# A change to a kernel

A Trainium2 kernel in raw Bass for eight cores. Each change is traced through the code before it is run; then its result is given, and at the end why.

## The inputs

The reference program's inputs, by name, type and shape, before any split over the cores:

~~~text
L0_attn_x: float32 [16, 256, 256]
L0_attn_Wq: float32 [256, 2048]
L0_attn_bq: float32 [2048]
L0_attn_Wk: float32 [256, 128]
L0_attn_bk: float32 [128]
L0_attn_Wv: float32 [256, 128]
L0_attn_bv: float32 [128]
L0_attn_Wo: float32 [2048, 256]
L0_attn_bo: float32 [256]
L0_ffn_SU_ug: float32 [256]
L0_ffn_SU_dp: float32 [1024]
L0_ffn_Wscale_ug: float32 [2048]
L0_ffn_Wscale_dp: float32 [256]
L0_ffn_W_up: float32 [1024, 256]
L0_ffn_W_gate: float32 [1024, 256]
L0_ffn_W_down: float32 [256, 1024]
L1_attn_Wqkv: float32 [256, 768]
L1_attn_Wo: float32 [256, 256]
L1_ffn_W_up: float32 [1024, 256]
L1_ffn_W_gate: float32 [1024, 256]
L1_ffn_W_down: float32 [256, 1024]
L2_attn_Wc: float32 [256, 64]
L2_attn_bc: float32 [64]
L2_attn_Wcq: float32 [64, 256]
L2_attn_bcq: float32 [256]
L2_attn_Wqr: float32 [64, 128]
L2_attn_bqr: float32 [128]
L2_attn_Wckv: float32 [256, 64]
L2_attn_bckv: float32 [64]
L2_attn_Wck: float32 [64, 256]
L2_attn_bck: float32 [256]
L2_attn_Wkr: float32 [256, 128]
L2_attn_bkr: float32 [128]
L2_attn_Wv: float32 [64, 256]
L2_attn_bv: float32 [256]
L2_attn_Wo: float32 [256, 256]
L2_attn_bo: float32 [256]
L2_ffn_w1: float32 [704, 256]
L2_ffn_w2: float32 [704, 256]
L2_ffn_w3: float32 [256, 704]
L3_attn_wq: float32 [256, 256]
L3_attn_wk: float32 [64, 256]
L3_attn_wv: float32 [64, 256]
L3_attn_wo: float32 [256, 256]
L3_ffn_lut: float32 [16]
L3_ffn_gate_idx: int32 [688, 256]
L3_ffn_up_idx: int32 [688, 256]
L3_ffn_down_idx: int32 [256, 688]
~~~

## The kernel

This version passes the check below. Parts that the changes do not touch are left out, as marked.

~~~python
from contextlib import ExitStack
from dataclasses import dataclass, field
from typing import Callable
import numpy as np
import concourse.bass as bass
import concourse.mybir as mybir
from concourse.alu_op_type import AluOpType as ALU
F32 = mybir.dt.float32
F32R = mybir.dt.float32r
BF16 = mybir.dt.bfloat16
I32 = mybir.dt.int32
U8 = mybir.dt.uint8
ACT = mybir.ActivationFunctionType
AX = mybir.AxisListType
P = 128
# ... lines 16 to 19 left out
DIM = 256
# ... lines 21 to 48 left out
    def sb(self, name, shape, dt=F32):
        if self.room is not None:
            return self.room.take(*shape[1:], dt=dt, name=name)
        return self.ctx.enter_context(self.nc.sbuf_tensor(f"{self.name}_{name}", shape, dt))
    def sem(self, name):
        self.sems.append(self.pool.take(f"{self.name}_{name}"))
        return self.sems[-1]
class Region:
    def __init__(self, ap):
        self.ap, self.taken = ap, 0
    def take(self, *shape, dt=F32):
        size = int(np.prod(shape))
        view = self.ap[:, self.taken:self.taken + size]
        self.taken += size
        assert self.taken <= self.ap.shape[1], (self.taken, self.ap.shape)
# ... lines 64 to 68 left out
        return view.rearrange(f"p ({' '.join(axes)}) -> p {' '.join(axes)}", **dict(zip(axes, shape)))
# ... lines 70 to 90 left out
def bring(order, stage, steps, behind):
    taken = [(stage, step, k) for step, k in steps]
    for step in taken:
        order.remove(step)
    at = order.index(behind) + 1
    order[at:at] = taken
def perform(nc, stages, order):
    def play(steps):
        for stage, step, k in order:
            if step in steps[stage]:
                steps[stage][step](k)
# ... lines 102 to 136 left out
class SplitWeights(Preparation):
    def __init__(self, nc, m, name, pieces, plain=(), ring=2, after=None, raw=None, within=None, start=0):
        self.nc, self.pieces, self.plain, self.RING, self.after, self.within, self.start = nc, pieces, plain, ring, after, within, start
        widest = max(int(np.prod(source.shape[1:])) for source, _, _ in pieces)
        self.raw = m.sb(f"{name}_raw", [P, self.RING, widest]) if raw is None else raw
        self.loaded = [m.sem(f"{name}_loaded{i}") for i in range(self.RING)]
        self.plain_loaded = m.sem(f"{name}_plain_loaded")
        self.hi_done, self.lo_done = m.sem(f"{name}_hi_done"), m.sem(f"{name}_lo_done")
    def raw_of(self, i):
        chunks, outputs = self.pieces[i][0].shape[1:]
        return self.raw[:, i % self.RING, 0:chunks * outputs].rearrange("p (a b) -> p a b", b=outputs)
    def load(self, sp, i):
        if i >= self.RING:
            sp.wait_ge(self.lo_done, i + 1 - self.RING)
        sp.dma_start(self.raw_of(i), self.pieces[i][0]).then_inc(self.loaded[i % self.RING], 16)
# ... lines 152 to 157 left out
    def round_hi(self, act, i):
        if i == 0 and self.after is not None:
            self.after(act)
        act.wait_ge(self.loaded[i % self.RING], 16 * (i // self.RING + 1))
# ... lines 162 to 187 left out
class OpeningWeights(SplitWeights):
    def __init__(self, nc, m, name, pieces, raws, transfers, biases):
        self.nc, self.pieces, self.raws, self.transfers, self.plain, self.after = nc, pieces, raws, transfers, [biases], None
        self.loaded = [m.sem(f"{name}_loaded{n}") for n in range(len(transfers))]
        self.transfer_of = {piece: n for n, (_, _, of) in enumerate(transfers) for piece in of}
# ... lines 193 to 196 left out
    def load(self, eng, n):
        target, source, _ = self.transfers[n]
        eng.dma_start(target, source).then_inc(self.loaded[n], 16)
    def round_hi(self, act, i):
        act.wait_ge(self.loaded[self.transfer_of[i]], 16)
        self.nc.scalar.copy(self.pieces[i][1], self.raw_of(i)).then_inc(self.hi_done, 1)
class AbsoluteSums(Preparation):
    RING = 3
    def __init__(self, m, name, matrices, raw, sums, after):
        self.halves, self.raw, self.sums, self.after = [], raw, sums, after
# ... lines 207 to 209 left out
        self.loaded = [m.sem(f"{name}_loaded{i}") for i in range(self.RING)]
# ... lines 211 to 215 left out
    def load(self, sp):
        self.after(sp)
        for k, source in enumerate(self.halves):
            if k >= self.RING:
                sp.wait_ge(self.summed, k + 1 - self.RING)
            sp.dma_start(self.raw_of(k), source).then_inc(self.loaded[k % self.RING], 16)
    def vector(self, dve, slot, slots):
        first, within = 5, 18
        for k in share(slot - first, within, len(self.halves)) if first <= slot < first + within else ():
            dve.wait_ge(self.loaded[k % self.RING], 16 * (k // self.RING + 1))
            dve.tensor_reduce(self.sums[:, k:k + 1], self.raw_of(k), AX.X, ALU.add,
                              apply_absolute_value=True).then_inc(self.summed, 1)
class TernaryScales(Preparation):
    def __init__(self, m, name, counts, sums, sums_ready, scales, halves, total):
        self.counts, self.sums, self.sums_ready, self.scales, self.halves, self.total = counts, sums, sums_ready, scales, halves, total
        self.ones = m.sb(f"{name}_ones", [P, P])
        self.both = m.sb(f"{name}_both", [P, len(counts)])
        self.set_up, self.totalled, self.added = m.sem(f"{name}_set_up"), m.sem(f"{name}_totalled"), m.sem(f"{name}_added")
        self.scaled, self.halved = m.sem(f"{name}_scaled"), m.sem(f"{name}_halved")
    def tensor(self, pe, slot, slots):
        if slot == 1:
            self.sums_ready(pe)
            pe.wait_ge(self.set_up, 1)
            pe.matmul(self.total, self.ones[:], self.sums, start=True, stop=True).then_inc(self.totalled, 1)
    def vector(self, dve, slot, slots):
        if slot == 0:
            dve.memset(self.ones[:], 1.0).then_inc(self.set_up, 1)
        if slot == 2:
            dve.wait_ge(self.totalled, 1)
            by_matrix = self.total.rearrange("p (k two) -> p k two", two=2)
            dve.tensor_reduce(self.both[:], by_matrix, AX.X, ALU.add).then_inc(self.added, 1)
            dve.wait_ge(self.added, 1)
            for k, count in enumerate(self.counts):
                dve.tensor_scalar(self.scales[:, k:k + 1], self.both[:, k:k + 1], 1.0 / count, QUANT_EPS,
                                  ALU.mult, ALU.add).then_inc(self.scaled, 1)
            dve.wait_ge(self.scaled, len(self.counts))
            for sign, factor in enumerate((0.5, -0.5)):
                dve.tensor_scalar(self.halves[:, sign], self.scales, factor, None, ALU.mult).then_inc(self.halved, 1)
        if slot == slots - 1:
            dve.wait_ge(self.halved, 2)
class TernaryWeights(Preparation):
    RING = 2
    def __init__(self, m, name, matrices, raw, below, after):
        self.matrices, self.raw, self.below, self.after = matrices, raw, below, after
        self.loaded = [m.sem(f"{name}_loaded{i}") for i in range(self.RING)]
        self.compared, self.done = m.sem(f"{name}_compared"), m.sem(f"{name}_done")
        self.count = 2 * len(matrices)
    def columns(self, i):
        size = int(np.prod(self.matrices[i // 2][0].shape[1:])) // 2
        return size, slice(i % 2 * size, (i % 2 + 1) * size)
    def sync(self, sp, slot, slots):
        if slot == 0:
            self.after(sp)
        for i in share(slot, slots, self.count):
            size, columns = self.columns(i)
            if i >= self.RING:
                sp.wait_ge(self.done, i + 1 - self.RING)
            sp.dma_start(self.raw[:, i % self.RING, 0:size], flat(self.matrices[i // 2][0])[:, columns]).then_inc(
                self.loaded[i % self.RING], 16)
    def vector(self, dve, slot, slots):
        for i in share(slot, slots, self.count):
            _, ternary, half, minus_half = self.matrices[i // 2]
            size, columns = self.columns(i)
            raw, below = self.raw[:, i % self.RING, 0:size], self.below[:, i % self.RING, 0:size]
            dve.wait_ge(self.loaded[i % self.RING], 16 * (i // self.RING + 1))
            if i >= self.RING:
                dve.wait_ge(self.done, i + 1 - self.RING)
            dve.tensor_scalar(below, raw, minus_half, None, ALU.is_lt).then_inc(self.compared, 1)
            dve.wait_ge(self.compared, i + 1)
            dve.scalar_tensor_tensor(out=ternary[:, columns], in0=raw, scalar=half, in1=below, op0=ALU.is_gt,
                                     op1=ALU.subtract).then_inc(self.done, 1)
        if slot == slots - 1:
# ... lines 288 to 321 stand in the diff
        self.until = 0
    def begin(self, fraction):
        at, self.until = self.until, round(fraction * self.count)
# ... lines 325 to 357 stand in the diff
                       (self.xb, self.xa, 2), (x0, self.xb, 3))[k]
        if k in (2, 5, 6):
            dve.wait_ge(self.merged, 7 * c + k)
# ... lines 361 to 367 stand in the diff
            c, v = divmod(8 * c + v - self.LAG, 8)
# ... lines 369 to 392 stand in the diff
                pool.wait_ge(self.lut_loaded, 16)
# ... lines 394 to 404 stand in the diff
                pool.dma_start(self.chunks[c - 2][1], self.x0[c % 2]).then_inc(self.stored[c % 2], 16)
    def wait_stored(self, eng, chunks):
        for parity, stored in enumerate(self.stored):
            eng.wait_ge(stored, 16 * len(range(parity, chunks, 2)))
class LookUpSpan(Preparation):
    def __init__(self, look_up, at, until):
        self.look_up, self.at, self.until = look_up, at, until
    def due(self, slot, slots):
        return [divmod(self.at + n, 8) for n in share(slot, early(slots), self.until - self.at)] if slot < early(slots) else []
    def scalar(self, act, slot, slots):
        self.look_up.scalar(act, self.due(slot, slots))
    def vector(self, dve, slot, slots):
        self.look_up.vector(dve, self.due(slot, slots))
    def gpsimd(self, pool, slot, slots):
        self.look_up.gpsimd(pool, self.due(slot, slots))
class Beside:
    def __init__(self, *preparations):
        self.preparations = preparations
    def sync(self, sp, slot, slots):
        for p in self.preparations:
            p.sync(sp, slot, slots)
    def tensor(self, pe, slot, slots):
        for p in self.preparations:
            p.tensor(pe, slot, slots)
    def scalar(self, act, slot, slots):
        for p in self.preparations:
            p.scalar(act, slot, slots)
    def vector(self, dve, slot, slots):
        for p in self.preparations:
            p.vector(dve, slot, slots)
    def gpsimd(self, pool, slot, slots):
        for p in self.preparations:
            p.gpsimd(pool, slot, slots)
class Norm:
    def __init__(self, m, consts, x_all):
        self.z = m.sb("z", [P, 2, TILES, DIM])
        self.stats = m.sb("stats", [P, 2, TILES, 6])
        self.mean_var = m.sb("mean_var", [P, 2, TILES, 2])
        self.rstd = m.sb("rstd", [P, 2, TILES, 1])
        self.minus_half = consts["minus_half"]
        self.eps = consts["eps"]
        self.z_ready, self.var_eps_ready = m.sem("z_ready"), m.sem("var_eps_ready")
        self.measured = m.sem("measured")
        self.rstd_ready, self.y_ready = m.sem("rstd_ready"), m.sem("y_ready")
        self.x_all = x_all
    def add_and_measure(self, dve, n, sublayer_out, x_res, factor=None):
        par = n % 2
        wait(dve, self.y_ready, TILES, n, -TILES)
        if factor is None:
            dve.tensor_tensor(self.z[:, par], sublayer_out, x_res, ALU.add).then_inc(self.z_ready, 1)
        else:
            dve.scalar_tensor_tensor(out=self.z[:, par], in0=sublayer_out, scalar=factor, in1=x_res,
                                     op0=ALU.mult, op1=ALU.add).then_inc(self.z_ready, 1)
        dve.wait_ge(self.z_ready, n + 1)
        for t in range(TILES):
            dve.bn_stats(self.stats[:, par, t], self.z[:, par, t]).then_inc(self.measured, 1)
        dve.wait_ge(self.measured, 3 * TILES * n + TILES)
        for t in range(TILES):
            dve.bn_aggr(self.mean_var[:, par, t], self.stats[:, par, t]).then_inc(self.measured, 2)
    def invert_root(self, pool, n):
        par = n % 2
        pool.wait_ge(self.measured, 3 * TILES * (n + 1))
        rstd = self.rstd[:, par, :, 0]
        wait(pool, self.y_ready, TILES, n, -TILES)
        pool.tensor_tensor(rstd, self.mean_var[:, par, :, 1], self.eps, ALU.add).then_inc(self.var_eps_ready, 1)
        pool.wait_ge(self.var_eps_ready, n + 1)
        pool.tensor_tensor(rstd, rstd, self.minus_half, ALU.pow).then_inc(self.rstd_ready, 1)
    def normalise(self, dve, n):
        par = n % 2
        dve.wait_ge(self.rstd_ready, n + 1)
        for t in range(TILES):
            dve.tensor_scalar(self.x_all[:, n % SEQS, t], self.z[:, par, t], self.mean_var[:, par, t, 0:1], self.rstd[:, par, t],
# ... lines 477 to 479 left out
    def store(self, sp, n, target, stored):
        self.wait_y(sp, n)
        sp.dma_start(target, self.x_all[:, n % SEQS]).then_inc(stored, 16)
# ... lines 483 to 500 left out
def of_chunk(scale, m):
    return scale[:, m:m + 1] if scale.shape[1] > 1 else scale[:]
H_RING = 3
def ffn_stage(nc, m_, i, turned, norm, bank, handed_over, hidden, w, act_func, act_scale=None, mul_scale=None, down_scale=None,
              x_to=None, stored=None, beside=Beside(), hidden_ready=None, down_ready=None):
# ... lines 506 to 538 left out
    def sync(sp):
        def besides(n):
            beside.sync(sp, n, SLOTS)
        def store(b):
            if x_to is not None:
                norm.store(sp, first + b, x_to(b), stored)
                if b == SEQS - 1:
                    sp.wait_ge(stored, 16 * SEQS)
        return {"beside": besides, "normalise": store}
    def tensor(pe):
# ... lines 549 to 552 left out
        def hidden_sides(n):
# ... lines 554 to 561 left out
            for side, weights in enumerate((w["act"], w["mul"])):
# ... lines 563 to 585 left out
    def scalar(act):
        def x_split(b):
            turned.to_hi(act, nc, first - SEQS + b, bank(X_BANKS[b]))
        def activate(n):
            act.wait_ge(sides_ready, n + 1)
            wait(act, h32_ready, 1, n, -1)
            nc.scalar.activation(acted[:, n % 2], pH(n)[:, 0], act_func,
                                 scale=1.0 if act_scale is None else of_chunk(act_scale, n % M)).then_inc(acted_ready, 1)
# ... lines 594 to 600 left out
    def vector(dve):
        def x_split(b):
            turned.to_lo(dve, first - SEQS + b, bank(X_BANKS[b]))
        def multiply(n):
# ... lines 605 to 607 left out
            if mul_scale is None:
                step = dve.tensor_tensor(h32[:, n % 2], side, acted[:, n % 2], ALU.mult)
            else:
                step = dve.scalar_tensor_tensor(out=h32[:, n % 2], in0=side, scalar=of_chunk(mul_scale, n % M),
# ... lines 612 to 635 left out
class FoldSources:
    FACTORS = ("signs_in", "signs_hidden", "act_scale", "mul_scale", "down_scale")
    def __init__(self, m, arrays, prefix, raw_region, factors, H):
        self.raw, taken = {}, 0
        self.shape = {n: arrays[f"{prefix}_{n}"].shape[1:] for n in FFN_MATRICES}
        for n, shape in self.shape.items():
            size = int(np.prod(shape))
            self.raw[n] = raw_region[:, taken:taken + size]
            taken += size
# ... lines 645 to 647 left out
        self.factor = {n: self.factors[:, int(end - count):int(end)] for n, count, end in zip(self.FACTORS, counts, ends)}
        self.loaded = {n: m.sem(f"{prefix}_{n}_loaded") for n in FFN_MATRICES + ("factors", "H")}
        self.transfers = [("factors", self.factors[:], arrays[f"{prefix}_factors"]), ("H", self.H[:], arrays["hadamard"])]
        self.transfers += [(n, self.raw[n], flat(arrays[f"{prefix}_{n}"])) for n in FFN_MATRICES]
    def load(self, sp):
        for n, target, source in self.transfers:
            sp.dma_start(target, source).then_inc(self.loaded[n], 16)
    def wait(self, eng, n):
        eng.wait_ge(self.loaded[n], 16)
def fold_stage(nc, m_, sources, w, ring, ring_free):
    RING = len(ring)
    size = {n: int(np.prod(shape)) for n, shape in sources.shape.items()}
    one, two = m_.sb("one", [P, size["down"]]), m_.sb("two", [P, size["down"]])
    crossed = {"down": two, "act": one, "mul": two}
    factors_scaled, down_scaled, paired = m_.sem("factors_scaled"), m_.sem("down_scaled"), m_.sem("paired")
    folded, folded_hi, folded_lo = m_.sem("folded"), m_.sem("folded_hi"), m_.sem("folded_lo")
    signs = {"act": sources.factor["signs_in"], "mul": sources.factor["signs_in"], "down": sources.factor["signs_hidden"]}
    steps = []
    for n in ("down", "act", "mul"):
        chunks, outputs = sources.shape[n]
        for i in range(chunks):
            for first in range(0, outputs, 512):
                steps.append((n, i, first, min(512, outputs - first)))
    begins = {n: [s for s, step in enumerate(steps) if step[0] == n][0] for n in FFN_MATRICES}
    PAIRINGS = ("down1", "down2", "down4", "act", "mul")
    schedule = [("scale", "factors"), ("scale", "down")] + [("cross", n) for n in PAIRINGS] + [("fold", s) for s in range(len(steps))]
    def cross(eng, target, source, n, distance):
        pairs = dict(two=2, r=distance * sources.shape[n][1])
        to, of = target.rearrange("p (g two r) -> p g two r", **pairs), source.rearrange("p (g two r) -> p g two r", **pairs)
        eng.tensor_tensor(to[:, :, 0], of[:, :, 0], of[:, :, 1], ALU.add).then_inc(paired, 1)
        eng.tensor_tensor(to[:, :, 1], of[:, :, 0], of[:, :, 1], ALU.subtract).then_inc(paired, 1)
    def tensor(pe):
        def fold(s):
            n, i, first, count = steps[s]
            if s == 0:
                sources.wait(pe, "H")
            if s < RING:
                pe.wait_ge(*ring_free)
            else:
                pe.wait_ge(folded_lo, s + 1 - RING)
            if s == begins[n]:
                pe.wait_ge(paired, 2 * (PAIRINGS.index("down4" if n == "down" else n) + 1))
            at = i * sources.shape[n][1] + first
            pe.matmul(ring[s % RING][:, 0:count], sources.H[:], crossed[n][:, at:at + count], start=True, stop=True).then_inc(folded, 1)
        return {"fold": fold}
    def scalar(act):
        def fold(s):
            n, i, first, count = steps[s]
            if s == 0:
                act.wait_ge(factors_scaled, 3)
            act.wait_ge(folded, s + 1)
            nc.scalar.activation(w[n][:, HI, i, first:first + count], ring[s % RING][:, 0:count], ACT.Identity,
                                 scale=signs[n][:, i:i + 1]).then_inc(folded_hi, 1)
        return {"fold": fold}
    def vector(dve):
        def scale(what):
# ... lines 704 to 713 left out
            chunks, outputs = sources.shape["down"]
            by_output = dict(a=chunks, b=outputs)
            dve.tensor_tensor(one.rearrange("p (a b) -> p a b", **by_output), sources.raw["down"].rearrange("p (a b) -> p a b", **by_output),
                              sources.factor["down_scale"].unsqueeze(1).to_broadcast([P, chunks, outputs]), ALU.mult).then_inc(down_scaled, 1)
        def fold(s):
            n, i, first, count = steps[s]
            dve.wait_ge(folded_hi, s + 1)
            dve.scalar_tensor_tensor(out=w[n][:, LO, i, first:first + count], in0=ring[s % RING][:, 0:count],
                                     scalar=signs[n][:, i:i + 1], in1=f32(w[n][:, HI, i, first:first + count]),
                                     op0=ALU.mult, op1=ALU.subtract).then_inc(folded_lo, 1)
        return {"scale": scale, "fold": fold}
    def gpsimd(pool):
        def pairing(n):
# ... lines 727 to 739 left out
            else:
                sources.wait(pool, "mul")
                pool.wait_ge(folded, begins["act"])
# ... lines 743 to 745 left out
    return stage, (folded_lo, len(steps))
QUAD = 32
PROB_PAIRS = 4
def heads_stage(nc, m_, i, turned_x, norm, bank, handed_over, consts, heads, kv_heads, dims, scale, w, split, rope, rooms, causal=False, beside=Beside()):
    SLOT = P // (4 if 3 * dims + 1 <= QUAD else 2)
# ... lines 751 to 817 left out
    turn_count = {turn: n + 1 for n, turn in enumerate(turns)}
# ... lines 819 to 854 left out
    set_up, first_tile_read = m_.sem("set_up"), m_.sem("first_tile_read")
# ... lines 856 to 876 left out
    for step, k in schedule:
        if step == "turn":
            number, waits = place(step, k, turn_count[k] - 1)
            bank_of[k], waits_of[k] = bank(number), waits
            left[number] = [(turn_copied, turn_count[k])] + ([(k_copied, k_order.index(k) + 1)] if k[0] == "k" else [])
# ... lines 882 to 901 left out
    def tensor(pe):
# ... lines 903 to 935 left out
        def turn(k):
            which, s, i = k
            for taken in waits_of[k]:
                pe.wait_ge(*taken)
# ... lines 940 to 943 left out
            if turn_count[k] == 1:
                pe.wait_ge(set_up, 3)
# ... lines 946 to 951 left out
        def add_mask(to, mask):
            return pe.matmul(to, consts["ident_bf16"], mask.unsqueeze(1).to_broadcast([P, 2, P]), start=False, stop=True,
                             skip_group_check=True)
        def scores(p):
# ... lines 956 to 962 left out
            if p < 2:
                for taken in (0, 1, 2) if causal else (2 * p, 2 * p + 1):
                    if taken in handed_over:
                        pe.wait_ge(*handed_over[taken])
            if p >= 2:
                pe.wait_ge(max_ready, p - 1)
            for t, (_, start, end) in reversed(list(enumerate(spans))):
# ... lines 970 to 976 left out
        def scoresT(p):
# ... lines 978 to 992 left out
            else:
                for t, (at, start, end) in enumerate(spans_T):
                    for n, (b, j) in enumerate(pair):
# ... lines 996 to 1002 left out
        def values(n):
# ... lines 1004 to 1011 left out
            for t, (at, start, end) in enumerate(spans_T):
                for g, (b, j) in enumerate(four):
# ... lines 1014 to 1018 left out
        def unstack(n):
            for taken in waits_of[n]:
                pe.wait_ge(*taken)
# ... lines 1022 to 1048 left out
    def scalar(act):
        def x_split(s):
            turned_x.to_hi(act, nc, first_n - SEQS + s, X_BANKS[s])
        def values_in(s):
            if s == 0:
                act.wait_ge(set_up, 3)
# ... lines 1055 to 1065 left out
        def turn(k):
# ... lines 1067 to 1071 left out
            if turn_count[k] == 1:
                act.wait_ge(set_up, 4)
# ... lines 1074 to 1078 left out
        def exponentials(p):
# ... lines 1080 to 1082 left out
            nc.scalar.activation(probs[:, p % PROB_PAIRS], home_T(p)[:, :, 0:WIDTH], ACT.Exp, scale=scale).then_inc(probs_ready, 1)
# ... lines 1084 to 1098 left out
    def vector(dve):
# ... lines 1100 to 1117 left out
        def turn(k):
# ... lines 1119 to 1122 left out
            if turn_count[k] == 1:
                dve.wait_ge(set_up, 4)
# ... lines 1125 to 1137 left out
        def maxima(p):
            s, b, first = of_pair(p)
            if p == 0:
                dve.wait_ge(set_up, 3)
            dve.wait_ge(scores_ready, p + 1)
            column = b * P + first * SLOT + GUARD
            to = f32(q_pad)[:, s, :, column:column + SLOT + 1:SLOT]
            if causal:
                for t in range(TILES):
                    dve.tensor_reduce(to[:, t], of_tile(p, t), AX.X, ALU.max, negate=True).then_inc((first_tile_read, max_ready)[t], 1)
            else:
                dve.tensor_reduce(to, pS[p % 2][:].rearrange("p t (j q) -> p t j q", j=2), AX.X, ALU.max,
                                  negate=True).then_inc(max_ready, 1)
        def divide(n):
# ... lines 1152 to 1156 left out
            to = o[:, s].rearrange("p t (a h d) -> p a t h d", h=4, d=dims)[:, first // 4:first // 4 + 2]
            for half in range(2):
                last = dve.tensor_tensor(to[:, half], quads[:, 2 * half:2 * half + 2, :, 0:dims],
# ... lines 1160 to 1173 left out
    def gpsimd(pool):
        def set_pads(_):
            norm.wait_y(pool, first_n - SEQS)
            split.all_split(pool)
            pool.memset(f32(k_pad).rearrange("p s t (h e) -> p (s t h) e", e=SLOT)[:, :, GUARD:SLOT], 1.0).then_inc(set_up, 1)
            pool.memset(f32(q_pad).rearrange("p s t (h e) -> p (s t h) e", e=SLOT)[:, :, GUARD:SLOT], 0.0).then_inc(set_up, 1)
            pool.memset(v.rearrange("p s t h e -> p (s t h) e")[:, :, dims:QUAD], 1.0).then_inc(set_up, 1)
        def clear_others(_):
            pool.wait_ge(*handed_over[3])
            pool.memset(f32(kT).rearrange("p r b j q -> p (r b j q)"), 0.0).then_inc(set_up, 1)
# ... lines 1184 to 1196 left out
SCORE_RING = 3
REDUCED = 4
def token_stage(nc, m_, i, turned_x, norm, bank, handed_over, consts, heads, nope, rope, scale, w, split, kept, shared, big, beside=Beside()):
# ... lines 1200 to 1208 left out
    schedule = [("set_up", 0), ("turn_x", 0), ("x_split", 0), ("latents", 0), ("bias_residual", 0), ("project", 0), ("rotate", 0),
# ... lines 1210 to 1238 left out
    set_up, bias_hi, bias_lo, res_biased = m_.sem("set_up"), m_.sem("bias_hi"), m_.sem("bias_lo"), m_.sem("res_biased")
# ... lines 1240 to 1253 left out
    def tensor(pe):
# ... lines 1255 to 1269 left out
        def project(n):
# ... lines 1271 to 1273 left out
            if n == 0:
                pe.wait_ge(set_up, 1)
# ... lines 1276 to 1344 left out
    def scalar(act):
# ... lines 1346 to 1350 left out
        def latents(s):
            act.wait_ge(lat_ready, s + 1)
            nc.scalar.activation(lat[:, HI, s], pX[s][:, 0:TOK], ACT.Identity, bias=kept["latent_bias"]).then_inc(lat_hi, 1)
# ... lines 1354 to 1358 left out
        def exponentials(n):
# ... lines 1360 to 1362 left out
            nc.scalar.activation(probs[:, n % 2], shifted[:, n % 2], ACT.Exp, scale=scale).then_inc(probs_ready, 1)
# ... lines 1364 to 1366 left out
        return {"set_up": set_biases, "x_split": x_split, "latents": latents, "project": copy_q, "exp": exponentials, "gather": values_hi}
    def vector(dve):
# ... lines 1369 to 1387 left out
        def products(n, k):
# ... lines 1389 to 1395 left out
            to = score_prod[:, (2 * n + k) % SCORE_RING].rearrange("p d (i j) -> p d i j", i=heads)
            dve.tensor_tensor(to, k_plain[:, dims].unsqueeze(2).to_broadcast([P, CHUNK, heads, heads]),
# ... lines 1398 to 1420 left out
        def weighted(n, k):
# ... lines 1422 to 1427 left out
            to = value_prod[:, k].rearrange("p j (i d) -> p j i d", i=heads)
            dve.tensor_tensor(to, v[:, others].unsqueeze(2).to_broadcast([P, CHUNK, heads, nope]),
# ... lines 1430 to 1453 left out
    def gpsimd(pool):
# ... lines 1455 to 1465 left out
        def rope_products(n):
# ... lines 1467 to 1470 left out
            for half in range(2):
                dims = slice(CHUNK // 2 * half, CHUNK // 2 * (half + 1))
                to = prod_rope[:, n % 2, dims].rearrange("p d (i j) -> p d i j", i=heads)
                pool.tensor_tensor(to, q[:, dims].unsqueeze(3).to_broadcast([P, CHUNK // 2, heads, heads]),
# ... lines 1475 to 1478 left out
        def set_rows(_):
            split.all_plain(pool)
            pool.memset(f32(ones_rows[:]), 1.0).then_inc(set_up, 1)
            pool.wait_ge(set_up, 1)
# ... lines 1483 to 1495 left out
        return {"set_up": set_rows, "rotate": turn_rotated, "bias_residual": bias_residual, "measure": measure, "prepare": prepare}
# ... lines 1497 to 1502 left out
class Sequence:
# ... lines 1504 to 1506 left out
    def ordinal(self, key, b):
# ... lines 1508 to 1510 left out
        if isinstance(body, int):
            before = sum(len(present(at)) for at in range(-1, body))
            return before + present(body).index(key) + 1
        before = len(present(-1)) + len(present(0)) + (body - 1) * len(self.keys)
        return before + [k for k, _ in self.keys].index(key) + 1
def wide_stage(nc, m_, i, norm, bank, consts, x_loaded, heads, scale, w, bias, split, rooms, beside=Beside(), load_ahead=()):
# ... lines 1517 to 1545 left out
    def split_at(slot):
        return [piece for piece, at in enumerate(SPLIT_SLOTS) if at == slot]
# ... lines 1548 to 1550 left out
    for b in range(-1, SEQS + 2):
        for at, (step, h) in enumerate(schedule):
# ... lines 1553 to 1574 left out
    set_up, v_cleared, res_biased = m_.sem("set_up"), m_.sem("v_cleared"), m_.sem("res_biased")
# ... lines 1576 to 1590 left out
    def tensor(pe):
# ... lines 1592 to 1704 left out
        def start(_):
            pe.wait_ge(set_up, 2)
            consts["loaded"](pe)
        return {"start": start, "turn_x": turn_x, "k": k_, "v": v_, "q": q_, "scores": scores, "scoresT": scoresT, "values": values,
                "turn_out": turn_out, "out": out, "turn_max": turn_max}
    def scalar(act):
# ... lines 1711 to 1722 left out
        def k_hi(k):
# ... lines 1724 to 1728 left out
            nc.scalar.activation(kT[:, par, HI], bank_q_of(("k", 0), b)[:, 0], ACT.Identity, bias=bias["k"]).then_inc(projected_hi, 1)
        def q_hi(k):
# ... lines 1731 to 1734 left out
            nc.scalar.activation(qT[:, HI, h], bank_q_of(("q", h), b)[:, 0], ACT.Identity, bias=bias["q"][:, h:h + 1]).then_inc(projected_hi, 1)
        def exponentials(k):
# ... lines 1737 to 1740 left out
            nc.scalar.activation(probs[:, h % WIDE_PROBS], pST[h % 2], ACT.Exp, scale=scale).then_inc(probs_ready, 1)
# ... lines 1742 to 1747 left out
    def vector(dve):
# ... lines 1749 to 1766 left out
        def k_lo(k):
# ... lines 1768 to 1772 left out
            dve.scalar_tensor_tensor(out=kT[:, par, LO], in0=bank_q_of(("k", 0), b)[:, 0], scalar=bias["k"], in1=f32(kT[:, par, HI]),
                                     op0=ALU.add, op1=ALU.subtract).then_inc(emptied_q, 1)
        def q_lo(k):
# ... lines 1776 to 1778 left out
            dve.scalar_tensor_tensor(out=qT[:, LO, h], in0=bank_q_of(("q", h), b)[:, 0], scalar=bias["q"][:, h:h + 1],
                                     in1=f32(qT[:, HI, h]), op0=ALU.add, op1=ALU.subtract).then_inc(emptied_q, 1)
        def v_biased(k):
# ... lines 1782 to 1784 left out
            for t in range(TILES):
                last = dve.tensor_tensor(v[:, par, t, 0:WD], bank_q_of(("v", 0), b)[:, t, 0:WD], bias["v"], ALU.add)
# ... lines 1787 to 1819 left out
        def start(_):
            dve.memset(v[:], 0.0).then_inc(v_cleared, 1)
            dve.memset(neg_max[:], 0.0).then_inc(set_up, 1)
            dve.wait_ge(v_cleared, 1)
            dve.memset(v[:, :, :, WD:WD + 1], 1.0).then_inc(set_up, 1)
            dve.wait_ge(set_up, 2)
# ... lines 1826 to 1832 left out
    def gpsimd(pool):
        def add_bias(k):
            b, h = k
            par = b % 2
            if h == 1:
                pool.wait_ge(turned, bank_t.ordinal(("turn_x", 0), b))
                for t in range(TILES):
                    last = pool.tensor_tensor(norm.x_all[:, b, t], norm.x_all[:, b, t], bias["out"], ALU.add)
# ... lines 1841 to 1870 left out
def into_tokens(order, ffn, count, tokens, recycle):
    bring(order, recycle, [("cleared", 0)], (ffn, "down", count - 4))
    bring(order, tokens, [("set_up", 0), ("turn_x", 0)], (recycle, "cleared", 0))
# ... lines 1874 to 1876 left out
def recycle_stage(semaphores, passed, recycled):
# ... lines 1878 to 1882 left out
    def gpsimd(pool):
        def clear(_):
            for sem, value in passed:
                pool.wait_ge(sem, value)
# ... lines 1887 to 1895 left out
def constants_stage(m, c, arrays, x_all, x_loaded, lut_loaded, masks, split):
    ident_loaded, masks_loaded, filled, cast = m.sem("ident_loaded"), m.sem("masks_loaded"), m.sem("filled"), m.sem("cast")
    c["loaded"] = lambda eng: eng.wait_ge(ident_loaded, 16)
# ... lines 1899 to 1902 left out
    def sync(sp):
        def load(_):
# ... lines 1905 to 1910 left out
            sp.dma_start(c["lut"], arrays["f3_lut"]).then_inc(lut_loaded, 16)
# ... lines 1912 to 1918 left out
    def vector(dve):
# ... lines 1920 to 1922 left out
        def cast_masks(_):
            dve.tensor_copy(c["ident_bf16"], c["ident"]).then_inc(cast, 1)
            dve.wait_ge(masks_loaded, 16)
            for i, n in enumerate(("mask_qk", "mask_kq")):
# ... lines 1927 to 1936 left out
def build(nc, arrays, output, looked_up):
# ... lines 1938 to 1950 left out
    with ExitStack() as ctx:
# ... lines 1952 to 1958 left out
        lut = LookedUpWeights(m, "lut", consts["lut"], lut_loaded, [
            (flat(arrays[f"f3_{n}"])[:, first:first + LookedUpWeights.CHUNK], flat(looked_up[n])[:, first:first + LookedUpWeights.CHUNK])
            for n in looked_up for first in range(0, int(np.prod(looked_up[n].shape[1:])), LookedUpWeights.CHUNK)])
# ... lines 1962 to 1977 left out
        def ternary(mem, layer, first, raw, below, after):
            w = carve(room(OF_FFN, 6144), f"f{layer}", FFN_MATRICES, 1)
            matrices = [(arrays[f"f{layer}_{n}"], flat(w[n][:, 0]), halves[:, 0, first + k:first + k + 1],
                         halves[:, 1, first + k:first + k + 1]) for k, n in enumerate(FFN_MATRICES)]
# ... lines 1982 to 1993 left out
        bias = {n: biases[:, int(end - size):int(end)] for n, end, size in zip(("k", "q", "v", "out"), ends, (1, heads, P, DIM))}
# ... lines 1995 to 2024 left out
        a0, ring_free = wide_stage(nc, mem, 0, norm, bank, consts, x_loaded, heads, float(1 / np.sqrt(np.float32(P))), w, bias, split, rooms,
# ... lines 2026 to 2028 left out
        fold_mem = Memory(nc, ctx, "fold", room(A0_RAW, 4096, "fold_"), pool)
        fold, f0_folded = fold_stage(nc, fold_mem, f0_sources, f0_w, [bank(4), bank(5)], ring_free)
# ... lines 2031 to 2058 left out
        order = in_order(start, a0, fold, f0, a1, f1)
        for what, behind in (("down1", 1), ("down2", 3), ("down4", 5), ("act", 7)):
            bring(order, fold, [("cross", what)], (a0, "values", (1, behind)))
        bring(order, fold, [("scale", "factors"), ("scale", "down")], (a0, "values", (1, 0)))
        for n in range(8):
            bring(order, fold, [("fold", 2 * n)], (a0, "scoresT", (1, 8 + n)))
            bring(order, fold, [("fold", 2 * n + 1)], (a0, "values", (1, 7 + n)))
        bring(order, fold, [("cross", "mul")], (fold, "fold", 7))
# ... lines 2067 to 2075 left out
        f2_w, f2_ternary = ternary(a2_mem, 2, 3, lut.buffers[:, 2:6].rearrange("p (r a) b -> p r (a b)", r=2),
                                   lut.buffers[:, 6:8].bitcast(BF16), lambda eng: lut.wait_stored(eng, len(lut.chunks)))
# ... lines 2078 to 2103 left out
        f3 = ffn_stage(nc, f3_mem, 7, turned, norm, bank, a3.leaves, FFN_HIDDEN[3], f3, ACT.Silu, x_to=x_to, stored=output_stored,
# ... lines 2105 to 2110 left out
        bring(order, f2, [("hidden", 0), ("beside", 0)], (a2, "other_weighted", 3))
        bring(order, f2, [("hidden", 1), ("halves", 0), ("beside", 1)], (a2, "gather", 1))
        bring(order, f2, [("hidden", 2), ("halves", 1), ("down", 0), ("beside", 2)], (a2, "measure", 1))
        into_heads(order, f2, 12, a3)
        from_heads(order, a3, f3, ("values", 15), ("values", 15), ("divide", 7))
        perform(nc, (start, a0, fold, f0, a1, f1, recycle, a2, f2, a3, f3), order)
def chunked(w):
    w = np.pad(w, ((0, -w.shape[0] % P), (0, 0)))
    return np.ascontiguousarray(w.reshape(-1, P, w.shape[1]).transpose(1, 0, 2))
def by_chunk(vector):
    return np.ascontiguousarray(vector.reshape(-1, P).T)
def on_every_partition(vector):
    return np.ascontiguousarray(np.broadcast_to(vector, (P, vector.shape[0])))
def widened(w, columns):
    return np.pad(w, ((0, 0), (0, columns - w.shape[1])))
def rope_table(heads, dims, pair_of, negative):
    frequencies = (np.float32(1) / np.float32(10000) ** (np.arange(0, dims, 2, dtype=np.float32) / np.float32(dims))).astype(np.float32)
    angle = (np.arange(TOK, dtype=np.float32)[None] * frequencies[:, None]).astype(np.float32).astype(np.float64)
    dim = np.repeat(np.arange(dims), heads)
    cos, sin = np.cos(angle)[pair_of[dim]], np.sin(angle)[pair_of[dim]] * np.where(negative[dim], -1, 1)[:, None]
    table = np.stack([cos, sin], 1).astype(np.float32)
    return np.pad(table, ((0, P - len(table)), (0, 0), (0, 0)))
def rope_by_token(dims, pair_of, negative):
    table = rope_table(1, dims, pair_of, negative)[0:dims]
    return np.ascontiguousarray(table.reshape(dims, 2, TILES, P).transpose(3, 2, 1, 0).reshape(P, 2 * TILES, dims))
def layout(i):
    a = {"x": i["L0_attn_x"].reshape(-1, TILES, P, DIM).transpose(0, 2, 1, 3)}
    row, col = np.arange(P)[:, None], np.arange(P)[None]
    a["ident"] = (row == col).astype(np.float32)
    a["masks"] = np.stack([np.where(col > row, MASKED, 0), np.where(row > col, MASKED, 0)], 1).astype(np.float32)
    bits = np.arange(P)[:, None] & np.arange(P)
    parity = sum((bits >> k) & 1 for k in range(7)) % 2
    a["hadamard"] = (1 - 2 * parity).astype(np.float32)
    a["a0_q"] = chunked(i["L0_attn_Wq"]).reshape(P, DC, -1, QUARTET * P).transpose(0, 2, 1, 3)
    a["a0_out"] = chunked(i["L0_attn_Wo"])
    a["a0_kv"] = np.concatenate([w.reshape(P, -1) for w in (chunked(i["L0_attn_Wk"]), chunked(widened(i["L0_attn_Wv"], 2 * P)))], 1)
    a["a0_biases"] = np.concatenate([by_chunk(i["L0_attn_bk"]), by_chunk(i["L0_attn_bq"]), on_every_partition(i["L0_attn_bv"]),
                                     on_every_partition(i["L0_attn_bo"])], 1)
    a["f0_act"], a["f0_mul"], a["f0_down"] = chunked(i["L0_ffn_W_gate"].T), chunked(i["L0_ffn_W_up"].T), chunked(i["L0_ffn_W_down"].T)
    hidden = FFN_HIDDEN[0]
    a["f0_factors"] = np.concatenate([by_chunk(i["L0_ffn_SU_ug"]), by_chunk(i["L0_ffn_SU_dp"]), by_chunk(i["L0_ffn_Wscale_ug"][hidden:]),
                                      by_chunk(i["L0_ffn_Wscale_ug"][:hidden]), on_every_partition(i["L0_ffn_Wscale_dp"])], 1)
    dims = 16
    halves = (np.arange(dims) % (dims // 2), np.arange(dims) < dims // 2)
    order = (np.arange(DIM // dims)[:, None] * dims + np.concatenate([np.arange(0, dims, 2), np.arange(1, dims, 2)])).ravel()
    a["a1_sides"] = chunked(np.concatenate([i["L1_attn_Wqkv"][:, :DIM][:, order], i["L1_attn_Wqkv"][:, DIM:2 * DIM][:, order]], 1))
    a["a1_v"], a["a1_out"] = chunked(i["L1_attn_Wqkv"][:, 2 * DIM:]), chunked(i["L1_attn_Wo"])
    a["a1_rope"] = rope_by_token(dims, *halves)
    a["f1_act"], a["f1_mul"], a["f1_down"] = chunked(i["L1_ffn_W_up"].T), chunked(i["L1_ffn_W_gate"].T), chunked(i["L1_ffn_W_down"].T)
    rope_dims = 8
    half = rope_dims // 2
    a["a2_latent"] = chunked(np.concatenate([i["L2_attn_Wc"], i["L2_attn_Wckv"]], 1))
    a["a2_latent_bias"] = by_chunk(np.concatenate([i["L2_attn_bc"], i["L2_attn_bckv"]]))
    of_q = np.concatenate([i["L2_attn_Wcq"], i["L2_attn_Wqr"]], 1)
    of_kv = np.concatenate([i["L2_attn_Wck"], i["L2_attn_Wv"]], 1)
    tok = np.zeros((P, of_q.shape[1] + of_kv.shape[1]), np.float32)
    tok[0:P // 2, 0:of_q.shape[1]], tok[P // 2:P, of_q.shape[1]:] = of_q, of_kv
    a["a2_tok"], a["a2_kr"] = chunked(tok), chunked(i["L2_attn_Wkr"])
    tok_bias = np.concatenate([i["L2_attn_bcq"], i["L2_attn_bqr"], i["L2_attn_bkr"], i["L2_attn_bck"], i["L2_attn_bv"]])
    a["a2_tok_bias"] = np.zeros((P, 2 * TOK), np.float32)
    for row in range(0, P, QUAD):
        a["a2_tok_bias"][row] = tok_bias[2 * TOK * (row // (P // 2)):][0:2 * TOK]
    a["a2_out"], a["a2_out_bias"] = chunked(i["L2_attn_Wo"]), on_every_partition(i["L2_attn_bo"])
    halves = (np.arange(rope_dims) % half, np.arange(rope_dims) < half)
    a["a2_rope"] = rope_by_token(rope_dims, *halves)
    a["f2_act"], a["f2_mul"] = (chunked(widened(i[f"L2_ffn_{n}"].T, PADDED[2])) for n in ("w1", "w2"))
    a["f2_down"] = chunked(i["L2_ffn_w3"].T)
    slot = np.arange(32)
    head = 4 * (4 * (slot // 16) + slot % 4) + slot // 4 % 4
    order = (head[:, None] * rope_dims + np.arange(rope_dims)).ravel()
    a["a3_sides"] = chunked(np.concatenate([i["L3_attn_wq"].T[:, order], i["L3_attn_wk"].T], 1))
    place = np.arange(32)
# ... lines 2183 to 2189 stand in the diff
    a["f3_down"] = chunked(np.pad(i["L3_ffn_down_idx"].T, ((0, pad), (0, 0)), constant_values=0))
    return {n: np.ascontiguousarray(v) for n, v in a.items()}
def kernel(**inputs):
    import concourse.bacc as bacc
    from concourse.bass_utils import run_bass_kernel_spmd
    arrays = layout({n: np.asarray(v) for n, v in inputs.items()})
    nc = bacc.Bacc("TRN2", target_bir_lowering=False, num_devices=CORES)
    drams = {n: nc.dram_tensor(f"in_{n}", (SEQS,) + v.shape[1:] if n == "x" else v.shape, I32 if v.dtype.kind == "i" else F32, kind="ExternalInput").ap()
             for n, v in arrays.items()}
    output = nc.dram_tensor("out", (SEQS, TOK, DIM), F32, kind="ExternalOutput").ap()
    looked_up = {n: nc.dram_tensor(f"looked_up_{n}", arrays[f"f3_{n}"].shape, F32, kind="Internal").ap() for n in FFN_MATRICES}
    build(nc, drams, output, looked_up)
    shared = {f"in_{n}": v for n, v in arrays.items() if n != "x"}
    own_x = arrays["x"].reshape(CORES, SEQS, P, TILES, DIM)
    result = run_bass_kernel_spmd(nc, [{"in_x": own_x[core], **shared} for core in range(CORES)], core_ids=list(range(CORES)))
    return np.concatenate([result.results[core]["out"] for core in range(CORES)], 0)
~~~

## The check

Each version is built for the chip and then run in the instruction-level simulator with its race detector on. The run must end, and the outputs must be finite and agree with the reference within bounds. A version can fail by a data race, a semaphore race, a deadlock, NaN or inf, wrong values, a read of memory that it has not written, or a refusal by the build. The simulator fills memory that was never written with NaN and refuses most reads of bytes that still belong to an earlier tile.

## Change 1, to the kernel above

~~~diff
--- before.py
+++ after.py
@@ -288,34 +288,21 @@
             dve.wait_ge(self.done, self.count)
 class LookedUpWeights:
     CHUNK, LEAVES, MERGES, LAG = 384, 8, 7, 2
-    FOLDS = (-7.5, -4.0, -2.0)
-    THRESHOLDS = (8.0, 4.0, 2.0, 1.0)
+    BITS = (8, 4, 2, 1)
     MERGES_AFTER = {1: (0,), 3: (1, 2), 5: (3,), 7: (4, 5, 6)}
-    @staticmethod
-    def order():
-        entries = []
-        for leaf in range(16):
-            bits = [leaf >> k & 1 for k in range(4)]
-            value = bits[0] + 0.5
-            for fold, bit in zip((2.0, 4.0, 7.5), bits[1:]):
-                value = fold + value if bit else fold - value
-            entries.append(int(value))
-        return entries
     def __init__(self, m, name, lut, lut_loaded, chunks):
         self.lut, self.lut_loaded, self.chunks = lut, lut_loaded, chunks
         C = self.CHUNK
         self.buffers = m.sb(f"{name}_buffers", [P, 8, C])
-        self.index = self.buffers[:, 0].bitcast(I32)
-        self.folded = [self.buffers[:, 1, 0:C // 2].bitcast(BF16), self.buffers[:, 1, C // 2:].bitcast(BF16), m.sb(f"{name}_folded", [P, C], BF16)[:]]
+        self.index = [self.buffers[:, n].bitcast(I32) for n in range(2)]
+        self.value = [self.buffers[:, n].bitcast(U8).rearrange("p (c byte) -> p c byte", byte=4)[:, :, 0] for n in range(2)]
         self.x0 = [self.buffers[:, 2], self.buffers[:, 3]]
         self.xa, self.xb = self.buffers[:, 4], self.buffers[:, 5]
         self.y = [self.buffers[:, 6], self.buffers[:, 7]]
-        self.low_bit = m.sb(f"{name}_low_bit", [P, 2, C], BF16)
-        self.bit = m.sb(f"{name}_bit", [P, 2, 3, C], U8)
+        self.bit = m.sb(f"{name}_bit", [P, 2, 4, C], U8)
         self.steps = m.sb(f"{name}_steps", [P, self.LEAVES])
-        self.fold_bias = m.sb(f"{name}_fold_bias", [P, 3])
         self.set_up, self.loaded, self.stored = m.sem(f"{name}_set_up"), m.sem(f"{name}_loaded"), [m.sem(f"{name}_stored{i}") for i in range(2)]
-        self.fold_ready, self.compared = m.sem(f"{name}_fold_ready"), m.sem(f"{name}_compared")
+        self.taken = m.sem(f"{name}_taken")
         self.leaf_ready, self.merged = m.sem(f"{name}_leaf_ready"), m.sem(f"{name}_merged")
         self.nc = m.nc
         self.count = 8 * (len(chunks) + 1) + 4
@@ -325,33 +312,22 @@
         return LookUpSpan(self, at, self.until)
     def leaf(self, c, v):
         return (self.x0[c % 2], self.y[0], self.xa, self.y[1], self.xb, self.y[0], self.xa, self.y[1])[v]
-    def fold(self, act, c, k):
-        if k == 0:
-            if c == 0:
-                act.wait_ge(self.set_up, 4)
-            act.wait_ge(self.loaded, 16 * (c + 1))
-        else:
-            act.wait_ge(self.fold_ready, 3 * c + k)
-        if c > 0:
-            act.wait_ge(self.compared, 4 * (c - 1) + k + 2)
-        of = self.index if k == 0 else self.folded[k - 1]
-        self.nc.scalar.activation(self.folded[k], of, ACT.Abs, bias=self.fold_bias[:, k:k + 1]).then_inc(self.fold_ready, 1)
     def write_leaf(self, act, c, v):
         if v == 0:
-            act.wait_ge(self.compared, 4 * (c + 1))
+            if c == 0:
+                act.wait_ge(self.set_up, 1)
+            act.wait_ge(self.taken, 4 * (c + 1))
             if c >= 2:
                 act.wait_ge(self.stored[c % 2], 16 * (c // 2))
         free = {1: 7 * (c - 1) + 4, 2: 7 * (c - 1) + 6, 3: 7 * (c - 1) + 5, 4: 7 * c, 5: 7 * c + 1, 6: 7 * c + 3, 7: 7 * c + 2}.get(v, 0)
         if free > 0:
             act.wait_ge(self.merged, free)
-        self.nc.scalar.activation(self.leaf(c, v), self.low_bit[:, c % 2], ACT.Identity, scale=self.steps[:, v:v + 1],
+        self.nc.scalar.activation(self.leaf(c, v), self.bit[:, c % 2, 3], ACT.Identity, scale=self.steps[:, v:v + 1],
                                   bias=self.lut[:, 2 * v:2 * v + 1]).then_inc(self.leaf_ready, 1)
     def scalar(self, act, due):
         for c, v in due:
             if 0 <= c - 1 < len(self.chunks):
                 self.write_leaf(act, c - 1, v)
-            if c < len(self.chunks) and v in (0, 2, 4):
-                self.fold(act, c, v // 2)
     def merge(self, dve, c, k):
         x0, y = self.x0[c % 2], self.y
         to, of, bit = ((x0, y[0], 1), (self.xa, y[1], 1), (x0, self.xa, 2), (self.xb, y[0], 1), (self.xa, y[1], 1),
@@ -361,7 +337,7 @@
         else:
             dve.wait_ge(self.leaf_ready, 8 * c + {0: 2, 1: 4, 3: 6, 4: 8}[k])
         if k == 0:
-            dve.wait_ge(self.compared, 4 * (c + 1))
+            dve.wait_ge(self.taken, 4 * (c + 1))
         dve.copy_predicated(to, self.bit[:, c % 2, 3 - bit], of).then_inc(self.merged, 1)
     def vector(self, dve, due):
         for c, v in due:
@@ -369,24 +345,19 @@
             if 0 <= c - 1 < len(self.chunks):
                 for k in self.MERGES_AFTER.get(v, ()):
                     self.merge(dve, c - 1, k)
-    def compare(self, pool, c, k):
+    def take_bit(self, pool, c, k):
         if k == 0:
             pool.wait_ge(self.loaded, 16 * (c + 1))
             if c >= 2:
                 pool.wait_ge(self.merged, 7 * (c - 1))
-        else:
-            pool.wait_ge(self.fold_ready, 3 * c + k)
         if k == 3 and c >= 2:
             pool.wait_ge(self.leaf_ready, 8 * (c - 1))
-        of = self.index if k == 0 else self.folded[k - 1]
-        to = self.low_bit[:, c % 2] if k == 3 else self.bit[:, c % 2, k]
-        pool.tensor_scalar(to, of, self.THRESHOLDS[k], None, ALU.is_ge).then_inc(self.compared, 1)
+        pool.tensor_scalar(self.bit[:, c % 2, k], self.value[c % 2], self.BITS[k], None, ALU.bitwise_and).then_inc(self.taken, 1)
     def load(self, pool, c):
         if c < len(self.chunks):
-            if c > 0:
-                pool.wait_ge(self.fold_ready, 3 * (c - 1) + 1)
-                pool.wait_ge(self.compared, 4 * (c - 1) + 1)
-            pool.dma_start(self.index, self.chunks[c][0]).then_inc(self.loaded, 16)
+            if c >= 2:
+                pool.wait_ge(self.taken, 4 * (c - 1))
+            pool.dma_start(self.index[c % 2], self.chunks[c][0]).then_inc(self.loaded, 16)
     def gpsimd(self, pool, due):
         for c, v in due:
             if c == 0 and v == 0:
@@ -394,11 +365,9 @@
                 self.load(pool, 0)
                 pairs = self.lut.rearrange("p (v two) -> p v two", two=2)
                 pool.tensor_tensor(self.steps[:], pairs[:, :, 1], pairs[:, :, 0], ALU.subtract).then_inc(self.set_up, 1)
-                for k, fold in enumerate(self.FOLDS):
-                    pool.memset(self.fold_bias[:, k:k + 1], fold).then_inc(self.set_up, 1)
             if c < len(self.chunks) and v in (0, 1, 3, 5):
-                self.compare(pool, c, (0, 1, 3, 5).index(v))
-            if c < len(self.chunks) and v == 6:
+                self.take_bit(pool, c, (0, 1, 3, 5).index(v))
+            if c < len(self.chunks) and v == 1:
                 self.load(pool, c + 1)
             if v == 3 and 0 <= c - 2 < len(self.chunks):
                 pool.wait_ge(self.merged, 7 * (c - 1))
@@ -2183,7 +2152,7 @@
     of_out = order.reshape(32, rope_dims)[4 * (2 * (place // 8) + place % 2) + place % 8 // 2].ravel()
     a["a3_v"], a["a3_out"] = chunked(i["L3_attn_wv"].T), chunked(i["L3_attn_wo"].T[of_out])
     a["a3_rope"] = rope_by_token(rope_dims, *halves)
-    a["f3_lut"] = on_every_partition(i["L3_ffn_lut"][LookedUpWeights.order()])
+    a["f3_lut"] = on_every_partition(i["L3_ffn_lut"])
     pad = PADDED[3] - FFN_HIDDEN[3]
     for n, name in (("act", "gate_idx"), ("mul", "up_idx")):
         a[f"f3_{n}"] = chunked(np.pad(i[f"L3_ffn_{name}"].T, ((0, 0), (0, pad)), constant_values=0))
~~~

### Trace

1. The hunks, in order.
 - Constants: `FOLDS`, `THRESHOLDS` and `order()` go, and `BITS = (8, 4, 2, 1)` comes.
 - Buffers: `index` becomes two int32 views of `buffers[:, 0]` and `buffers[:, 1]`. `value` is byte 0 of each word as U8. `folded`, `low_bit` and `fold_bias` go. `bit` grows from `[P, 2, 3, C]` to `[P, 2, 4, C]` U8.
 - Semaphores: `fold_ready` and `compared` go, and `taken` comes.
 - ScalarE: `fold` goes, and `write_leaf` waits on `set_up` 1 and `taken` and reads `bit[:, c % 2, 3]`.
 - VectorE: `merge` 0 waits on `taken`.
 - GpSimd: `compare` becomes `take_bit` with `ALU.bitwise_and`. `load` alternates buffers and is called at v == 1. The bias memsets go.
 - Layout: `f3_lut` is in natural order.

2. Space. `folded` freed 384 x 2 = 768 B, `low_bit` freed 2 x 384 x 2 = 1536 B and `fold_bias` freed 12 B. `bit` grows by 2 x 384 = 768 B. The total shrinks, and one semaphore fewer is taken.

3. Views. `self.buffers[:, n].bitcast(U8)` has 1536 bytes per partition. The rearrangement with byte=4 and `[:, :, 0]` gives 384 elements at step 4, starting on the low byte of each int32. Indices of a 16-entry table fit there if the words are little-endian. A one-byte operand may start anywhere, so alignment holds.

4. Does the selection still reach entry i of the table? Leaf v is `lut[2v] + steps[v] * low`, with low = value & 1, which is 0 or 1 in `bit[..., 3]`. Merge 0 puts `y[0]` (leaf 1) over x0 by `bit[:, c % 2, 3 - 1]`, which is k = 2, BITS 2. Merge 2 uses index 1, BITS 4. Merge 6 uses index 0, BITS 8. For index 13 = 1101b, bit 3 picks the xb half (leaves 4 to 7), bit 2 picks leaves 6 and 7, bit 1 clear picks leaf 6, and low 1 gives entry 13. Natural order agrees with `i["L3_ffn_lut"]`. The mask bytes are now 8, 4 or 2 where they were 1. A nonzero test treats them alike, though the Trainium skill does not say how the predicate tests them.

5. Can a load overwrite an index still being read? `load(c + 1)` runs at slot v = 1 of chunk c. For c = 0, load(1) writes buffer 1, which has no earlier reader, and needs no wait. For c = 1, load(2) waits `taken` >= 4 * (2 - 1) = 4, so chunk 0's four extractions are complete before buffer 0 is rewritten. For c = 5, load(6) waits 20, which covers chunks 0 to 4, and chunk 4 was the last user of buffer 0. After the last chunk `load` does nothing because of its `c < len(self.chunks)` test.

6. Both buffers count on one `loaded`. Could two transfers be in flight and fill one another's count? The skill page on DMA warns of exactly that. At v = 0 of chunk c the Pool queue waits `loaded` >= 16 * (c + 1) in `take_bit(pool, c, 0)`. `load(c + 1)` is issued at v = 1, behind that wait. So chunk c has fully landed before chunk c + 1 starts. Only one transfer is in flight: load(0) ends at 16 before load(1), and load(6) starts only once the count is 96. No mixing occurs.

7. The mask buffers. `take_bit(c, 0)` for c = 2 waits `merged` >= 7, so chunk 0's seven merges are done before slots 0 to 2 of that parity are written. For c = 5 it waits 28, which covers chunks 0 to 3, the right parity among them. `k == 3` waits `leaf_ready` >= 8 * (c - 1), which is 8 for c = 2, so all of chunk 0's leaves have read the low bit. The k = 1 and 2 writes stand behind the k = 0 wait on the same queue.

8. The removed Pool waits on `fold_ready` ordered reads of ScalarE output, which no longer exists. The removed `fold` carried ScalarE's `loaded` wait and its `set_up` 4. `write_leaf(0, 0)` now waits `set_up` 1, the increment of the `steps` operation, itself issued behind `lut_loaded` 16. That covers both `steps` and the table. It also waits `taken` 4, and chunk 5 waits 24. `taken` comes from one in-order engine, four per chunk, so the count identifies which operations finished.

9. Is there a cycle? Chunk c's leaves run at chunk slots c + 1 and need `taken` 4(c + 1), produced at v = 5 of chunk c. `take_bit` for c = 2 needs `merged` 7, from chunk 0's merges, which `vector` runs with c - 1 = 0, shifted by the lag in its `divmod`. Pool reaches c = 2 needing only work of slots before it. `load(2)` needs `taken` 4, already issued earlier on Pool. No circular wait appears. The `merged` counts behind the stores are unchanged.

10. Neighbouring users of the buffers. The ternary stage takes `lut.buffers[:, 2:6]` and `[:, 6:8]` behind `wait_stored`. Buffers 0 and 1 lie outside that range. A store of the last chunk depends on its merges, which depend on all its `taken`, so no index access is left over.

11. Operand legality of the new instruction: `pool.tensor_scalar(self.bit[:, c % 2, k], self.value[c % 2], self.BITS[k], None, ALU.bitwise_and)`. Input and output are both U8 in SBUF, which GpSimd can reach. The operation is the new part. The removed code used `is_ge` on Pool, and the other Pool lines printed use add, subtract, mult and pow, all arithmetic. No printed Pool line carries a bitwise operation. The Trainium skill describes raw-bit AND, OR, XOR and shifts as a mode of VectorE's stream converters, where both stream and immediate pass unconverted. For GpSimd it says the ordinary elementwise path computes in fp32, and names only a same-dtype 32-bit integer `TENSOR_TENSOR` add as native integer work. Nothing gives GpSimd a raw-bit path for a U8 `tensor_scalar`. A bitwise operation placed there is the kind of engine and operation pair that the compiler back end checks, so refusal is the likely outcome. The evidence is an inference from the two engines' descriptions rather than a stated prohibition.

12. The ScalarE read of U8 as an activation input is a conversion to fp32 of 0 or 1, and the earlier fold already read an int32 input there. The Trainium skill does not list U8 for ACTIVATE, but no conflict is visible.

13. Weighing. The loads, masks, leaves and merges are ordered, the table order is consistent, and space falls. What stays open is `ALU.bitwise_and` on the Pool queue, a build-time matter that comes before any simulated access. The forecast is a refusal by the build at the first `take_bit`. If that instruction were accepted, the remaining traced lines would give correct values.

Verdict before the run: the build refuses it (chance of passing: 27 in 100).

### Result

The version was refused by the build.

~~~text
AssertionError: tensor_scalar on nc.gpsimd: op0=bitwise_and and op1=bypass must each be one of bypass, add, subtract, mult, max, min, is_equal, is_gt, is_ge, is_le, is_lt, the Pool engine's TENSOR_SCALAR op set (neuron-cc: NCC_IXCG966 "Instruction engine check failed (Pool)"; a bit-vector op pair is a Vector-engine-only form there, NCC_IBIR766). not_equal and the bit-vector ops run on nc.vector.tensor_scalar; divide, pow, mod and abs_max on neither engine's tensor_scalar
  line 406, in gpsimd: p.gpsimd(pool, slot, slots)
  line 388, in gpsimd: self.look_up.gpsimd(pool, self.due(slot, slots))
  line 369, in gpsimd: self.take_bit(pool, c, (0, 1, 3, 5).index(v))
  line 355, in take_bit: pool.tensor_scalar(self.bit[:, c % 2, k], self.value[c % 2], self.BITS[k], None, ALU.bitwise_and).then_inc(self.taken, 1)
~~~

## Trying a fix

Step 11 of the trace found it: `take_bit` issues `tensor_scalar` with `op0=bitwise_and` on `nc.gpsimd`, outside the Pool engine's TENSOR_SCALAR op set (NCC_IXCG966). The message's own alternative, `nc.vector.tensor_scalar`, keeps direct extraction; `load` must then wait for the previous transfer itself.

~~~diff
--- before.py
+++ after.py
@@ -343,17 +343,21 @@
         for c, v in due:
             c, v = divmod(8 * c + v - self.LAG, 8)
+            if 0 <= c < len(self.chunks) and v in (0, 1, 3, 5):
+                self.take_bit(dve, c, (0, 1, 3, 5).index(v))
             if 0 <= c - 1 < len(self.chunks):
                 for k in self.MERGES_AFTER.get(v, ()):
                     self.merge(dve, c - 1, k)
-    def take_bit(self, pool, c, k):
+    def take_bit(self, dve, c, k):
         if k == 0:
-            pool.wait_ge(self.loaded, 16 * (c + 1))
+            dve.wait_ge(self.loaded, 16 * (c + 1))
             if c >= 2:
-                pool.wait_ge(self.merged, 7 * (c - 1))
+                dve.wait_ge(self.merged, 7 * (c - 1))
         if k == 3 and c >= 2:
-            pool.wait_ge(self.leaf_ready, 8 * (c - 1))
-        pool.tensor_scalar(self.bit[:, c % 2, k], self.value[c % 2], self.BITS[k], None, ALU.bitwise_and).then_inc(self.taken, 1)
+            dve.wait_ge(self.leaf_ready, 8 * (c - 1))
+        dve.tensor_scalar(self.bit[:, c % 2, k], self.value[c % 2], self.BITS[k], None, ALU.bitwise_and).then_inc(self.taken, 1)
     def load(self, pool, c):
         if c < len(self.chunks):
+            if c >= 1:
+                pool.wait_ge(self.loaded, 16 * c)
             if c >= 2:
                 pool.wait_ge(self.taken, 4 * (c - 1))
@@ -366,6 +370,4 @@
                 pairs = self.lut.rearrange("p (v two) -> p v two", two=2)
                 pool.tensor_tensor(self.steps[:], pairs[:, :, 1], pairs[:, :, 0], ALU.subtract).then_inc(self.set_up, 1)
-            if c < len(self.chunks) and v in (0, 1, 3, 5):
-                self.take_bit(pool, c, (0, 1, 3, 5).index(v))
             if c < len(self.chunks) and v == 1:
                 self.load(pool, c + 1)
~~~

VectorE accepts the operation. After the `LAG` shift, chunk c's extractions follow the last merges of chunk c - 2, so its own `merged` wait cannot block it, and they precede chunk c's leaves at c + 1. `load(c)` waits `loaded` 16 * c, so transfers never mix, and `taken` still guards each buffer. No space is added. The remaining risks are the encoding of the U8 immediate and the predicate's reading of 2, 4 and 8, both small. Chance of passing: 84 in 100.

The patched version passed the check.

The run confirms that the patched version builds and passes; it was not run on a chip. The patch cures the fault for the check and keeps direct extraction. It gives up extraction on Pool beside the merges, since both now share VectorE's queue. "`load` must then wait for the previous transfer itself" holds only while both buffers share `loaded`; one semaphore per buffer would also separate the counts. No hunk was tested alone.

## Why change 1 failed

The deciding rule comes from the assertion: Pool's `tensor_scalar` accepts bypass, add, subtract, mult, max, min and the listed comparisons, while bit-vector operations belong to the Vector engine's form. Before the change these lines were protected by `ALU.is_ge`, which is in that set. The first `take_bit` that the build reaches is enough to stop it.

On a chip. The build refuses this version, so no program exists and nothing reaches a chip.

The trace in hindsight. The forecast was right. Step 11 decided it: it singled out `bitwise_and` on Pool and contrasted VectorE's raw-bit mode with GpSimd's fp32 elementwise path. It called this an inference, so the engine's operation list was guessed rather than known; the message supplies it.

Step 9 has a false sentence: "Pool reaches c = 2 needing only work of slots before it". `take_bit(2, 0)` stands at item (2, 0) and waits `merged` 7. Item (2, 1) gives 8 * 2 + 1 - 2 = 15, so (1, 7), where merges 4, 5 and 6 of chunk 0 are issued. The count therefore comes from a later item, on VectorE's separate queue, and no cycle follows from that. On VectorE's own queue the same placement would put the wait ahead of those merges, so the patched version extracts after the `LAG` shift.

Step 8 is false where it says that the removed Pool waits on `fold_ready` ordered reads of ScalarE output. That holds for those in `compare`. The one in `load` held the next transfer into `index` until ScalarE's fold 0 had read the old indices. It can go because ScalarE no longer reads `index`.

The byte view and table order of steps 3 and 4 reappear unchanged in the patched version, whose outputs agreed with the reference, which settles both for the simulator.

To carry over. When a change gives a `tensor_scalar` on Pool a new ALU operation, check it against the set that engine accepts for that instruction. Of the two engines' `tensor_scalar`, as the message puts it, only the Vector engine's runs bit-vector operations and `not_equal`, and neither runs `divide`, `pow`, `mod` and `abs_max`. If the instruction then moves to another queue, recheck its waits against what that queue issues later, and what its old queue no longer waits for.
